# A change to a kernel

A Trainium2 kernel in raw Bass. Each change is traced through the code before it is run; then its result is given, and at the end why.

## The inputs

From the reference program:

~~~python
kernel_name = 'mk_cond_resid_d4_seqx_r2_0e01d8'
~~~

The reference program's inputs, by name, type and shape:

~~~text
x: float32 [128, 128, 512]
itok_B_0_7: int32 [128]
condB_deltat: float32 [128]
itok_B_0_63: int32 [128]
itok_B_0_8: int32 [128]
L0_cond_weight: float32 [8, 512, 512]
L0_cond_bias: float32 [8, 512]
L1_cond_amplitudes: float32 [64]
L1_cond_frequencies: float32 [64]
L2_cond_W: float32 [64, 512, 512]
L2_cond_b: float32 [64, 512]
L3_cond_W1: float32 [10, 512, 128]
L3_cond_b1: float32 [10, 128]
L3_cond_W2: float32 [10, 128, 512]
L3_cond_b2: float32 [10, 512]
L3_cond_gamma: float32 [10, 512]
L3_cond_beta: float32 [10, 512]
~~~

## The kernel

This version passes the check below.

~~~python
import concourse.bass as bass
from concourse import mybir
from contextlib import ExitStack
fp32 = mybir.dt.float32
fp32r = mybir.dt.float32r
i32 = mybir.dt.int32
ALU = mybir.AluOpType
ACT = mybir.ActivationFunctionType
LN_EPS = 1e-5
PI = 3.14159265358979
PI_BELOW = 3.1415925
TWO_PI = (6.28125, 1.9350051879882812e-3, 3.0199159819388e-7)
ROUND = 12582912.0
def conditioned_residual_stack(
    nc: bass.Bass,
    xT: bass.AP,
    subject: bass.AP,
    category: bass.AP,
    language: bass.AP,
    delta_t: bass.AP,
    W0T: bass.AP,
    b0: bass.AP,
    amp_tok: bass.AP,
    freq_tok: bass.AP,
    W2: bass.AP,
    b2: bass.AP,
    W1: bass.AP,
    b1T: bass.AP,
    Wup: bass.AP,
    bup: bass.AP,
    gamma: bass.AP,
    beta: bass.AP,
    out: bass.AP,
):
    B, P, C, N = xT.shape
    S, D = b0.shape
    K = b2.shape[0]
    L, A = b1T.shape[1], b1T.shape[0]
    SOON, LATER = 8, B // 4
    XB, WB, BB, X3B, OB = 4, 3, 2, 4, 3
    LAST = B - 1
    WD = C * D
    PERIOD, AHEAD = 12, 4
    ctx = ExitStack()
    with ctx:
        def sb(name, shape, dt=fp32):
            return ctx.enter_context(nc.sbuf_tensor(name, shape, dt))
        def pb(name, shape):
            return ctx.enter_context(nc.psum_tensor(name, shape, fp32))
        def sem(name):
            return ctx.enter_context(nc.semaphore(name))
        wup_sb = sb("wup_sb", [A, L * D])
        bup_sb = sb("bup_sb", [P, L * D])
        gamma_sb = sb("gamma_sb", [P, L * D])
        beta_sb = sb("beta_sb", [P, L * D])
        b1_sb = sb("b1_sb", [A, L])
        ident = sb("ident", [P, P])
        signed_swap = sb("signed_swap", [N, N])
        ids = sb("ids", [1, 6 * B], i32)
        cos1 = sb("cos1", [N, B])
        sin1 = sb("sin1", [N, B])
        eps = sb("eps", [N, 1])
        minus_half = sb("minus_half", [N, 1])
        w0_in = sb("w0_in", [P, WD])
        b0_in = sb("b0_in", [P, D])
        w0_hi = sb("w0_hi", [P, WD], fp32r)
        w0_lo = sb("w0_lo", [P, WD], fp32r)
        b0_sb = sb("b0_sb", [P, D])
        x_in = [sb(f"x_in{i}", [P, C * N]) for i in range(XB)]
        x_hi = [sb(f"x_hi{i}", [P, C * N], fp32r) for i in range(2)]
        x_lo = [sb(f"x_lo{i}", [P, C * N], fp32r) for i in range(2)]
        w2_in = [sb(f"w2_in{i}", [P, WD]) for i in range(WB)]
        w2_hi = sb("w2_hi", [P, WD], fp32r)
        w2_lo = sb("w2_lo", [P, WD], fp32r)
        b2_in = [sb(f"b2_in{i}", [P, D]) for i in range(BB)]
        w1_in = [sb(f"w1_in{i}", [P, C * A]) for i in range(2)]
        x1 = sb("x1", [N, D])
        mix = sb("mix", [N, N])
        x2T_hi = sb("x2T_hi", [P, C * N], fp32r)
        x2T_lo = sb("x2T_lo", [P, C * N], fp32r)
        x3 = [sb(f"x3_{i}", [N, D]) for i in range(X3B)]
        x3b = [sb(f"x3b{i}", [N, D]) for i in range(2)]
        x3T = sb("x3T", [P, C * N])
        hT = sb("hT", [A, N])
        yb = [sb(f"yb{i}", [N, D]) for i in range(OB)]
        stats = sb("stats", [N, 6])
        mean_var = sb("mean_var", [N, 2])
        var_eps = sb("var_eps", [N, 1])
        rstd = sb("rstd", [N, 1])
        ps_l0 = pb("ps_l0", [N, D])
        ps_mix = pb("ps_mix", [P, C * N])
        ps_l2 = pb("ps_l2", [N, D])
        ps_x3T = pb("ps_x3T", [P, C * N])
        ps_y = [pb(f"ps_y{i}", [N, D]) for i in range(2)]
        ps_hT = pb("ps_hT", [A, N])
        ps_diag = pb("ps_diag", [N, N])
        stats_cols = sb("stats_cols", [P, 16])
        icols = stats_cols[:, 8:12].bitcast(i32)
        cols = stats_cols[:, 0:5]
        dt_col, amp_col, freq_col = (stats_cols[:, n:n + 1] for n in (5, 6, 7))
        key_col, rank, earlier = (stats_cols[:, n:n + 1] for n in (12, 13, 14))
        irows = x3[0][:, 0:2 * B].bitcast(i32)
        place_row = x3[0][:, 2 * B:3 * B]
        subject_row = x3[0][:, 3 * B:4 * B]
        key_row = x3T[:, 0:B]
        compared = x3T[:, B:2 * B]
        same = x3T[:, 2 * B:3 * B]
        dt_wide = x3T[:, 3 * B:4 * B]
        onehot = hT[:, :]
        reached = mix[:, :]
        ang, turns, angle_sin, angle_cos = (x1[:, n * B:(n + 1) * B] for n in range(4))
        dt_sb, power, sine, cosine = (x3[X3B - 1][:, n * B:(n + 1) * B] for n in range(4))
        small_loaded = sem("small_loaded")
        bup_loaded = sem("bup_loaded")
        wup_loaded = sem("wup_loaded")
        b1_loaded = sem("b1_loaded")
        beta_loaded = sem("beta_loaded")
        gamma_loaded = sem("gamma_loaded")
        w0_loaded = sem("w0_loaded")
        x_loaded = [sem(f"x_loaded{i}") for i in range(XB)]
        w2_loaded = [sem(f"w2_loaded{i}") for i in range(WB)]
        b2_loaded = [sem(f"b2_loaded{i}") for i in range(BB)]
        w1_loaded = [sem(f"w1_loaded{i}") for i in range(2)]
        out_stored = [sem(f"out_stored{i}") for i in range(OB)]
        zeroed = sem("zeroed")
        consts_made = sem("consts_made")
        places_made = sem("places_made")
        onehot_made = sem("onehot_made")
        sorted_done = sem("sorted_done")
        ids_made = sem("ids_made")
        dt_made = sem("dt_made")
        power_made = sem("power_made")
        chained = sem("chained")
        angles_reduced = sem("angles_reduced")
        trig_made = sem("trig_made")
        coef_made = sem("coef_made")
        w0_folded = sem("w0_folded")
        w0_hi_made = [sem(f"w0_hi_made{half}") for half in range(2)]
        w0_lo_made = sem("w0_lo_made")
        b0_made = sem("b0_made")
        x_hi_made = sem("x_hi_made")
        x_lo_made = sem("x_lo_made")
        l0_done = sem("l0_done")
        mix_done = sem("mix_done")
        l2_hi_done = sem("l2_hi_done")
        l2_done = sem("l2_done")
        x3T_done = sem("x3T_done")
        hT_done = sem("hT_done")
        up_done = sem("up_done")
        x1_made = sem("x1_made")
        diag_made = sem("diag_made")
        mix_made = sem("mix_made")
        x2T_hi_made = sem("x2T_hi_made")
        x2T_lo_made = sem("x2T_lo_made")
        w2_folded = sem("w2_folded")
        w2_hi_made = sem("w2_hi_made")
        w2_lo_made = sem("w2_lo_made")
        x3_made = sem("x3_made")
        x3T_made = sem("x3T_made")
        hT_made = sem("hT_made")
        x3bias_made = sem("x3bias_made")
        x3beta_made = sem("x3beta_made")
        y_made = sem("y_made")
        stats_made = sem("stats_made")
        mean_made = sem("mean_made")
        var_eps_made = sem("var_eps_made")
        rstd_made = sem("rstd_made")
        scaled_made = sem("scaled_made")
        out_made = sem("out_made")
        block = ctx.enter_context(nc.Block())
        def sample_of(eng, s):
            return eng.value_load(ids[0:1, bass.ds(s, 1)], min_val=0, max_val=B - 1)
        def subject_of(eng, s):
            return eng.value_load(ids[0:1, bass.ds(B + s, 1)], min_val=0, max_val=S - 1)
        def category_of(eng, s):
            return eng.value_load(ids[0:1, bass.ds(2 * B + s, 1)], min_val=0, max_val=K - 1)
        def language_of(eng, s):
            return eng.value_load(ids[0:1, bass.ds(3 * B + s, 1)], min_val=0, max_val=L - 1)
        def is_first(eng, s):
            return eng.value_load(ids[0:1, bass.ds(4 * B + s, 1)], min_val=0, max_val=1)
        def ordinal_of(eng, s):
            return eng.value_load(ids[0:1, bass.ds(5 * B + s, 1)], min_val=1, max_val=S)
        def diagonal_of(tile):
            return bass.AP(tile[:, :].tensor, 0, [[WD, P], [D + P, C], [1, P]])
        def landed(s, n):
            return 16 * (s // n + 1)
        halves = (slice(0, WD // 2), slice(WD // 2, WD))
        @block.sync
        def _(sp):
            sp.dma_start(irows[:, B:2 * B], subject.partition_broadcast(P)).then_inc(small_loaded, 16)
            for n, ids_dram in enumerate((subject, category, language)):
                sp.dma_start(icols[:, n + 1:n + 2], ids_dram.rearrange("a b -> b a")).then_inc(small_loaded, 16)
            sp.dma_start(dt_col, delta_t.rearrange("a b -> b a")).then_inc(small_loaded, 16)
            sp.dma_start(amp_col, amp_tok).then_inc(small_loaded, 16)
            sp.dma_start(freq_col, freq_tok).then_inc(small_loaded, 16)
            sp.dma_start(b1_sb[:, :], b1T).then_inc(b1_loaded, 16)
            sp.dma_start(bup_sb[:, :], bup.rearrange("l d -> (l d)").partition_broadcast(P)).then_inc(bup_loaded, 16)
            sp.sem_inc(w0_lo_made, 2)
            sp.sem_inc(b0_made, 1)
            sp.wait_ge(ids_made, 2)
            def loads_of(j, s, n):
                return (s - j) * (16 // n) + 16 * (j // n) + 16
            def fetch_w0(sub):
                sp.dma_start(w0_in[:, :], W0T[bass.ds(sub, 1)].rearrange("o p c d -> p (o c d)")).then_inc(w0_loaded, 16)
                sp.dma_start(b0_in[:, :], b0[bass.ds(sub, 1)].rearrange("o d -> (o d)").partition_broadcast(P))\
                    .then_inc(w0_loaded, 16)
            def load_w0(s):
                first, sub, ordinal = is_first(sp, s), subject_of(sp, s), ordinal_of(sp, s)
                with sp.If(first):
                    sp.wait_ge(w0_lo_made, 2 * ordinal)
                    sp.wait_ge(b0_made, ordinal)
                    fetch_w0(sub)
            def load_x(s, k, j):
                if k >= XB:
                    sp.wait_ge(x_lo_made, s - XB + 1)
                sp.dma_start(x_in[j % XB][:, :], xT[bass.ds(sample_of(sp, s), 1)].rearrange("o p c n -> p (o c n)"))\
                    .then_inc(x_loaded[j % XB], 16)
            def load_w2(s, k, j):
                cat = category_of(sp, s)
                if k >= WB:
                    sp.wait_ge(w2_lo_made, 2 * s - 2 * WB + 2)
                sp.dma_start(w2_in[j % WB][:, :], W2[bass.ds(cat, 1)].rearrange("o p c d -> p (o c d)"))\
                    .then_inc(w2_loaded[j % WB], 16)
            def load_b2(s, k, j):
                cat = category_of(sp, s)
                if k >= BB:
                    sp.wait_ge(x3_made, s - BB + 1)
                sp.dma_start(b2_in[j % BB][:, :], b2[bass.ds(cat, 1)].rearrange("o d -> (o d)").partition_broadcast(P))\
                    .then_inc(b2_loaded[j % BB], 16)
            def load_w1(s, k, j):
                lang = language_of(sp, s)
                if k >= 2:
                    sp.wait_ge(hT_done, s - 1)
                sp.dma_start(w1_in[j % 2][:, :], W1[:, bass.ds(lang, 1)].rearrange("p o c a -> p (o c a)"))\
                    .then_inc(w1_loaded[j % 2], 16)
            def store_out(s, j):
                sample = sample_of(sp, s)
                sp.wait_ge(out_made, s + 1)
                sp.dma_start(out[bass.ds(sample, 1)].rearrange("o n d -> n (o d)"), yb[j % OB][:, :])\
                    .then_inc(out_stored[j % OB], 16)
            load_x(0, 0, 0)
            fetch_w0(subject_of(sp, 0))
            load_w2(0, 0, 0)
            load_b2(0, 0, 0)
            load_x(1, 1, 1)
            load_w2(1, 1, 1)
            load_w1(0, 0, 0)
            load_b2(1, 1, 1)
            load_x(2, 2, 2)
            load_w0(1)
            sp.dma_start(wup_sb[:, :], Wup.rearrange("p l d -> p (l d)")).then_inc(wup_loaded, 16)
            load_w2(2, 2, 2)
            load_w1(1, 1, 1)
            sp.dma_start(beta_sb[:, :], beta.rearrange("l d -> (l d)").partition_broadcast(P)).then_inc(beta_loaded, 16)
            load_x(3, 3, 3)
            load_w0(2)
            sp.dma_start(gamma_sb[:, :], gamma.rearrange("l d -> (l d)").partition_broadcast(P))\
                .then_inc(gamma_loaded, 16)
            load_w0(3)
            def step(s, k, j):
                if k < LAST - 2:
                    load_w2(s + 3, k + 3, j + 3)
                if k < LAST - 1:
                    load_b2(s + 2, k + 2, j + 2)
                if k >= 2:
                    store_out(s - 2, j - 2)
                if k < LAST - 3:
                    load_x(s + 4, k + 4, j + 4)
                    load_w0(s + 4)
                if k < LAST - 1:
                    load_w1(s + 2, k + 2, j + 2)
            for s in range(AHEAD):
                step(s, s, s)
            with nc.Fori(AHEAD, B - AHEAD - PERIOD + 1, PERIOD, engines=[sp.engine]) as i:
                for j in range(PERIOD):
                    step(i + j, PERIOD, AHEAD + j)
            for s in range(B - AHEAD, B):
                step(s, s, s)
            for s in range(B - 2, B):
                store_out(s, s)
            for b in range(OB):
                sp.wait_ge(out_stored[b], 16 * ((B - b + OB - 1) // OB))
        @block.gpsimd
        def _(pool):
            pool.iota(icols[:, 0:1], pattern=[[0, 1]], base=0, channel_multiplier=1).then_inc(places_made, 1)
            pool.iota(irows[:, 0:B], pattern=[[1, B]], base=0, channel_multiplier=0).then_inc(places_made, 1)
            pool.memset(ident[:, :], 0.0).then_inc(zeroed, 1)
            pool.memset(signed_swap[:, :], 0.0).then_inc(zeroed, 1)
            pool.memset(minus_half[:, :], -0.5).then_inc(zeroed, 1)
            pool.memset(eps[:, :], LN_EPS).then_inc(zeroed, 1)
            pool.wait_ge(zeroed, 4)
            pool.affine_select(out=ident[:, :], in_=ident[:, :], compare_op=ALU.not_equal, fill=1.0,
                               base=0, pattern=[[-1, P]], channel_multiplier=1).then_inc(consts_made, 1)
            pairs = signed_swap[:, :].rearrange("p (f e) -> p e f", e=2)
            pool.affine_select(out=pairs[:, 1], in_=pairs[:, 1], compare_op=ALU.not_equal, fill=1.0,
                               base=0, pattern=[[-2, N // 2]], channel_multiplier=1).then_inc(consts_made, 1)
            pool.affine_select(out=pairs[:, 0], in_=pairs[:, 0], compare_op=ALU.not_equal, fill=-1.0,
                               base=-1, pattern=[[-2, N // 2]], channel_multiplier=1).then_inc(consts_made, 1)
            pool.wait_ge(dt_made, 1)
            for places in (slice(0, SOON), slice(SOON, LATER)):
                pool.tensor_tensor(power[:, places], amp_col.broadcast_to([N, places.stop - places.start]),
                                   dt_sb[:, places], ALU.pow).then_inc(power_made, 1)
            pool.wait_ge(consts_made, 3)
            def fold_w0(s):
                if s == 0:
                    pool.wait_ge(w0_loaded, 32)
                    pool.tensor_tensor(diagonal_of(w0_in), diagonal_of(w0_in),
                                       ident[:, :].unsqueeze(1).broadcast_to([P, C, P]), ALU.add).then_inc(w0_folded, 1)
                    return
                first = is_first(pool, s)
                with pool.If(first):
                    ordinal = ordinal_of(pool, s)
                    pool.wait_ge(w0_loaded, 32 * ordinal)
                    pool.tensor_tensor(diagonal_of(w0_in), diagonal_of(w0_in),
                                       ident[:, :].unsqueeze(1).broadcast_to([P, C, P]), ALU.add).then_inc(w0_folded, 1)
            def fold_w2(s):
                pool.wait_ge(w2_loaded[s % WB], landed(s, WB))
                pool.tensor_tensor(diagonal_of(w2_in[s % WB]), diagonal_of(w2_in[s % WB]),
                                   ident[:, :].unsqueeze(1).broadcast_to([P, C, P]), ALU.add).then_inc(w2_folded, 1)
            def rest_of_x(s):
                pool.wait_ge(x_hi_made, s + 1)
                pool.tensor_tensor(x_lo[s % 2][:, :], x_in[s % XB][:, :], x_hi[s % 2][:, :].bitcast(fp32),
                                   ALU.subtract).then_inc(x_lo_made, 1)
            def inverse_deviation(s):
                pool.wait_ge(mean_made, s + 1)
                pool.tensor_tensor(var_eps[:, :], mean_var[:, 1:2], eps[:, :], ALU.add).then_inc(var_eps_made, 1)
                if s >= 1:
                    pool.wait_ge(out_made, s)
                pool.wait_ge(var_eps_made, s + 1)
                pool.tensor_tensor(rstd[:, :], var_eps[:, :], minus_half[:, :], ALU.pow).then_inc(rstd_made, 1)
            def add_up_bias(s, lang):
                pool.wait_ge(x3_made, s + 1)
                if s >= 2:
                    pool.wait_ge(y_made, s - 1)
                pool.tensor_tensor(x3b[s % 2][:, :], x3[s % X3B][:, :], bup_sb[:, bass.ds(lang * D, D)], ALU.add)\
                    .then_inc(x3bias_made, 1)
            def add_beta(s, lang):
                pool.wait_ge(x3T_done, s + 1)
                pool.wait_ge(x3bias_made, s + 1)
                pool.tensor_tensor(x3[s % X3B][:, :], x3[s % X3B][:, :], beta_sb[:, bass.ds(lang * D, D)], ALU.add)\
                    .then_inc(x3beta_made, 1)
            pool.wait_ge(ids_made, 2)
            rest_of_x(0)
            fold_w0(0)
            fold_w2(0)
            rest_of_x(1)
            fold_w2(1)
            fold_w0(1)
            fold_w0(2)
            pool.tensor_tensor(power[:, LATER:], amp_col.broadcast_to([N, B - LATER]), dt_sb[:, LATER:], ALU.pow)\
                .then_inc(power_made, 1)
            pool.wait_ge(bup_loaded, 16)
            for s in range(B):
                if s >= 2:
                    inverse_deviation(s - 2)
                if s < LAST - 1:
                    pool.wait_ge(w2_lo_made, 2 * s + 2)
                    rest_of_x(s + 2)
                    fold_w2(s + 2)
                lang = language_of(pool, s)
                add_up_bias(s, lang)
                if s == 0:
                    pool.wait_ge(beta_loaded, 16)
                add_beta(s, lang)
                if s < LAST - 2:
                    fold_w0(s + 3)
            inverse_deviation(LAST - 1)
            inverse_deviation(LAST)
        @block.scalar
        def _(act):
            act.wait_ge(angles_reduced, 1)
            act.activation(sine, angle_sin, ACT.Sin).then_inc(trig_made, 1)
            act.wait_ge(angles_reduced, 2)
            act.activation(cosine, angle_cos, ACT.Sin).then_inc(trig_made, 1)
            act.wait_ge(coef_made, 2)
            act.wait_ge(consts_made, 3)
            def make_diag(s):
                if s >= 1:
                    act.wait_ge(mix_made, s)
                act.activation(ps_diag[:, :], ident[:, :], ACT.Copy, scale=cos1[:, s:s + 1]).then_inc(diag_made, 1)
            def round_x(s):
                if s >= 2:
                    act.wait_ge(l0_done, s - 1)
                act.wait_ge(x_loaded[s % XB], landed(s, XB))
                act.activation(x_hi[s % 2][:, :], x_in[s % XB][:, :], ACT.Copy).then_inc(x_hi_made, 1)
            def convert_w0():
                for n, half in enumerate(halves):
                    act.activation(w0_hi[:, half], w0_in[:, half], ACT.Copy).then_inc(w0_hi_made[n], 1)
                act.activation(b0_sb[:, :], b0_in[:, :], ACT.Copy).then_inc(b0_made, 1)
            def round_w0(s):
                if s == 0:
                    act.wait_ge(w0_folded, 1)
                    convert_w0()
                    return
                first = is_first(act, s)
                with act.If(first):
                    ordinal = ordinal_of(act, s)
                    act.wait_ge(w0_folded, ordinal)
                    act.wait_ge(l0_done, s)
                    act.wait_ge(x1_made, s)
                    convert_w0()
            def round_w2(s, n):
                if n == 0:
                    act.wait_ge(w2_folded, s + 1)
                    if s >= 1:
                        act.wait_ge(w2_lo_made, 2 * s)
                        act.wait_ge(l2_hi_done, s)
                act.activation(w2_hi[:, halves[n]], w2_in[s % WB][:, halves[n]], ACT.Copy).then_inc(w2_hi_made, 1)
            def round_x2T(s):
                if s >= 1:
                    act.wait_ge(l2_done, s)
                act.wait_ge(mix_done, s + 1)
                act.activation(x2T_hi[:, :], ps_mix[:, :], ACT.Copy).then_inc(x2T_hi_made, 1)
            def relu_hT(s, lang):
                if s >= 1:
                    act.wait_ge(up_done, s)
                act.wait_ge(hT_done, s + 1)
                act.activation(hT[:, :], ps_hT[:, :], ACT.Relu, bias=b1_sb[:, bass.ds(lang, 1)]).then_inc(hT_made, 1)
            def copy_x3T(s):
                if s >= 1:
                    act.wait_ge(hT_done, s)
                act.wait_ge(x3T_done, s + 1)
                act.activation(x3T[:, :], ps_x3T[:, :], ACT.Copy).then_inc(x3T_made, 1)
            round_x(0)
            round_w0(0)
            make_diag(0)
            round_w2(0, 0)
            round_w2(0, 1)
            round_x(1)
            round_x2T(0)
            round_w0(1)
            make_diag(1)
            act.wait_ge(b1_loaded, 16)
            for s in range(B):
                if s >= 1:
                    relu_hT(s - 1, language_of(act, s - 1))
                if s < LAST - 1:
                    round_x(s + 2)
                    if s == X3B - 1:
                        act.wait_ge(coef_made, 4)
                    make_diag(s + 2)
                if s < LAST:
                    round_w2(s + 1, 0)
                    round_w2(s + 1, 1)
                copy_x3T(s)
                if s < LAST - 1:
                    round_w0(s + 2)
                if s < LAST:
                    round_x2T(s + 1)
            relu_hT(LAST, language_of(act, LAST))
        @block.vector
        def _(dve):
            chain = [0]
            def link(ins):
                chain[0] += 1
                ins.then_inc(chained, 1)
                dve.wait_ge(chained, chain[0])
            dve.wait_ge(small_loaded, 16 * 7)
            dve.wait_ge(places_made, 2)
            link(dve.tensor_copy(cols[:, 0:4], icols[:, :]))
            link(dve.tensor_copy(place_row, irows[:, 0:B]))
            link(dve.tensor_copy(subject_row, irows[:, B:2 * B]))
            link(dve.scalar_tensor_tensor(out=key_row, in0=subject_row, scalar=float(B), in1=place_row,
                                          op0=ALU.mult, op1=ALU.add))
            link(dve.scalar_tensor_tensor(out=key_col, in0=cols[:, 1:2], scalar=float(B), in1=cols[:, 0:1],
                                          op0=ALU.mult, op1=ALU.add))
            link(dve.tensor_scalar(compared, key_row, key_col, None, ALU.is_lt))
            link(dve.tensor_reduce(rank, compared, mybir.AxisListType.X, ALU.add))
            dve.tensor_scalar(onehot, place_row, rank, None, ALU.is_equal).then_inc(onehot_made, 1)
            dve.tensor_copy(dt_wide, dt_col.broadcast_to([P, P])).then_inc(onehot_made, 1)
            dve.tensor_scalar(reached, place_row, rank, None, ALU.is_ge).then_inc(onehot_made, 1)
            link(dve.tensor_scalar(compared, place_row, cols[:, 0:1], None, ALU.is_lt))
            link(dve.tensor_scalar(same, subject_row, cols[:, 1:2], None, ALU.is_equal))
            link(dve.tensor_tensor(same, same, compared, ALU.mult))
            link(dve.tensor_reduce(earlier, same, mybir.AxisListType.X, ALU.add))
            dve.tensor_scalar(cols[:, 4:5], earlier, 0.0, None, ALU.is_equal).then_inc(onehot_made, 1)
            dve.wait_ge(sorted_done, 1)
            dve.tensor_copy(ids[:, 0:4 * B], ps_l0[0:1, :]).then_inc(ids_made, 1)
            dve.tensor_copy(ids[:, 4 * B:6 * B], ps_l2[0:1, 0:2 * B]).then_inc(ids_made, 1)
            dve.tensor_copy(dt_sb, ps_mix[:, 0:B]).then_inc(dt_made, 1)
            dve.wait_ge(dt_made, 1)
            link(dve.tensor_scalar(ang, dt_sb, freq_col, None, ALU.mult))
            for red, shift in ((angle_sin, 0.0), (angle_cos, 0.25)):
                link(dve.tensor_scalar(turns, ang, 0.5 / PI, shift, ALU.mult, ALU.add))
                link(dve.tensor_scalar(turns, turns, ROUND, None, ALU.add))
                link(dve.tensor_scalar(turns, turns, ROUND, None, ALU.subtract))
                link(dve.scalar_tensor_tensor(out=red, in0=turns, scalar=-TWO_PI[0], in1=ang,
                                              op0=ALU.mult, op1=ALU.add))
                for part in TWO_PI[1:]:
                    link(dve.scalar_tensor_tensor(out=red, in0=turns, scalar=-part, in1=red,
                                                  op0=ALU.mult, op1=ALU.add))
                link(dve.tensor_scalar(red, red, shift * 2 * PI, None, ALU.add))
                dve.tensor_scalar(red, red, PI_BELOW, -PI_BELOW, ALU.min, ALU.max).then_inc(angles_reduced, 1)
            def coefficients(places):
                dve.tensor_tensor(sin1[:, places], power[:, places], sine[:, places], ALU.mult).then_inc(coef_made, 1)
                link(dve.tensor_tensor(cosine[:, places], power[:, places], cosine[:, places], ALU.mult))
                dve.tensor_scalar(cos1[:, places], cosine[:, places], 1.0, None, ALU.add).then_inc(coef_made, 1)
            dve.wait_ge(power_made, 1)
            dve.wait_ge(trig_made, 2)
            coefficients(slice(0, SOON))
            dve.wait_ge(coef_made, 2)
            dve.wait_ge(consts_made, 3)
            def make_mix(s):
                if s >= 1:
                    dve.wait_ge(mix_done, s)
                dve.wait_ge(diag_made, s + 1)
                dve.scalar_tensor_tensor(out=mix[:, :], in0=signed_swap[:, :], scalar=sin1[:, s:s + 1],
                                         in1=ps_diag[:, :], op0=ALU.mult, op1=ALU.add).then_inc(mix_made, 1)
            def split_w0(ordinal):
                for n, half in enumerate(halves):
                    dve.wait_ge(w0_hi_made[n], ordinal)
                    dve.tensor_tensor(w0_lo[:, half], w0_in[:, half], w0_hi[:, half].bitcast(fp32),
                                      ALU.subtract).then_inc(w0_lo_made, 1)
            def rest_of_w0(s):
                if s == 0:
                    split_w0(1)
                    return
                first = is_first(dve, s)
                with dve.If(first):
                    ordinal = ordinal_of(dve, s)
                    dve.wait_ge(l0_done, s)
                    split_w0(ordinal)
            def rest_of_w2(s, n):
                half = halves[n]
                if s >= 1 and n == 0:
                    dve.wait_ge(l2_done, s)
                dve.wait_ge(w2_hi_made, 2 * s + n + 1)
                dve.tensor_tensor(w2_lo[:, half], w2_in[s % WB][:, half], w2_hi[:, half].bitcast(fp32),
                                  ALU.subtract).then_inc(w2_lo_made, 1)
            def finish_l0(s):
                if s >= 1:
                    dve.wait_ge(mix_done, s)
                dve.wait_ge(l0_done, s + 1)
                dve.tensor_tensor(x1[:, :], ps_l0[:, :], b0_sb[:, :], ALU.add).then_inc(x1_made, 1)
            def rest_of_x2T(s):
                if s >= 1:
                    dve.wait_ge(l2_done, s)
                dve.wait_ge(x2T_hi_made, s + 1)
                dve.tensor_tensor(x2T_lo[:, :], ps_mix[:, :], x2T_hi[:, :].bitcast(fp32), ALU.subtract)\
                    .then_inc(x2T_lo_made, 1)
            def finish_l2(s):
                dve.wait_ge(b2_loaded[s % BB], landed(s, BB))
                dve.wait_ge(l2_done, s + 1)
                dve.tensor_tensor(x3[s % X3B][:, :], ps_l2[:, :], b2_in[s % BB][:, :], ALU.add).then_inc(x3_made, 1)
            def statistics(s):
                y = ps_y[s % 2]
                dve.wait_ge(x3bias_made, s + 1)
                dve.wait_ge(up_done, s + 1)
                dve.tensor_tensor(y[:, :], y[:, :], x3b[s % 2][:, :], ALU.add).then_inc(y_made, 1)
                dve.wait_ge(y_made, s + 1)
                dve.bn_stats(stats[:, :], y[:, :]).then_inc(stats_made, 1)
                dve.wait_ge(stats_made, s + 1)
                dve.bn_aggr(mean_var[:, :], stats[:, :]).then_inc(mean_made, 1)
            def centre(s):
                lang = language_of(dve, s)
                y = ps_y[s % 2]
                dve.wait_ge(mean_made, s + 1)
                dve.scalar_tensor_tensor(out=y[:, :], in0=y[:, :], scalar=mean_var[:, 0:1],
                                         in1=gamma_sb[:, bass.ds(lang * D, D)],
                                         op0=ALU.subtract, op1=ALU.mult).then_inc(scaled_made, 1)
            def finish_norm(s):
                if s >= OB:
                    dve.wait_ge(out_stored[s % OB], landed(s, OB) - 16)
                dve.wait_ge(x3beta_made, s + 1)
                dve.wait_ge(scaled_made, s + 1)
                dve.wait_ge(rstd_made, s + 1)
                dve.scalar_tensor_tensor(out=yb[s % OB][:, :], in0=ps_y[s % 2][:, :], scalar=rstd[:, 0:1],
                                         in1=x3[s % X3B][:, :], op0=ALU.mult, op1=ALU.add).then_inc(out_made, 1)
            make_mix(0)
            rest_of_w0(0)
            finish_l0(0)
            rest_of_w0(1)
            for s in range(B):
                rest_of_x2T(s)
                rest_of_w2(s, 0)
                rest_of_w2(s, 1)
                if s < LAST:
                    make_mix(s + 1)
                if s == 2:
                    dve.wait_ge(gamma_loaded, 16)
                if s >= 2:
                    centre(s - 2)
                finish_l2(s)
                if s >= 2:
                    finish_norm(s - 2)
                if s < LAST:
                    finish_l0(s + 1)
                if s == X3B - 2:
                    dve.wait_ge(power_made, 3)
                    coefficients(slice(SOON, B))
                    dve.wait_ge(coef_made, 4)
                if s >= 1:
                    statistics(s - 1)
                if s < LAST - 1:
                    rest_of_w0(s + 2)
            centre(LAST - 1)
            finish_norm(LAST - 1)
            statistics(LAST)
            centre(LAST)
            finish_norm(LAST)
        @block.tensor
        def _(pe):
            pe.wait_ge(onehot_made, 4)
            for n in range(4):
                pe.matmul(ps_l0[0:1, n * B:(n + 1) * B], cols[:, n:n + 1], onehot, start=True, stop=True)
            pe.matmul(ps_l2[0:1, 0:B], cols[:, 4:5], onehot, start=True, stop=True)
            pe.matmul(ps_l2[0:1, B:2 * B], cols[:, 4:5], reached, start=True, stop=True)
            pe.matmul(ps_mix[:, 0:B], dt_wide, onehot, start=True, stop=True).then_inc(sorted_done, 1)
            pe.wait_ge(ids_made, 2)
            def l0_front(s, ordinal):
                pe.wait_ge(w0_hi_made[0], ordinal)
                pe.wait_ge(w0_hi_made[1], ordinal)
                if s >= 1:
                    pe.wait_ge(x1_made, s)
                pe.wait_ge(x_hi_made, s + 1)
                for c in range(C):
                    pe.matmul(ps_l0[:, :], x_hi[s % 2][:, c * N:(c + 1) * N], w0_hi[:, c * D:(c + 1) * D],
                              start=(c == 0), stop=False)
                pe.wait_ge(x_lo_made, s + 1)
                for c in range(C // 2):
                    pe.matmul(ps_l0[:, :], x_lo[s % 2][:, c * N:(c + 1) * N], w0_hi[:, c * D:(c + 1) * D],
                              start=False, stop=False)
            def l0_back(s, ordinal):
                for c in range(C // 2, C):
                    pe.matmul(ps_l0[:, :], x_lo[s % 2][:, c * N:(c + 1) * N], w0_hi[:, c * D:(c + 1) * D],
                              start=False, stop=False)
                pe.wait_ge(b0_made, ordinal + 1)
                pe.wait_ge(w0_lo_made, 2 * ordinal + 2)
                for c in range(C):
                    mm = pe.matmul(ps_l0[:, :], x_hi[s % 2][:, c * N:(c + 1) * N], w0_lo[:, c * D:(c + 1) * D],
                                   start=False, stop=(c == C - 1))
                mm.then_inc(l0_done, 1)
            def rotate(s):
                if s >= 1:
                    pe.wait_ge(x2T_lo_made, s)
                pe.wait_ge(mix_made, s + 1)
                pe.wait_ge(x1_made, s + 1)
                for c in range(C):
                    mm = pe.matmul(ps_mix[:, c * N:(c + 1) * N], x1[:, c * P:(c + 1) * P], mix[:, :],
                                   start=True, stop=True)
                mm.then_inc(mix_done, 1)
            def l2(s):
                if s >= 1:
                    pe.wait_ge(x3_made, s)
                pe.wait_ge(w2_hi_made, 2 * s + 2)
                pe.wait_ge(x2T_hi_made, s + 1)
                for c in range(C):
                    pe.matmul(ps_l2[:, :], x2T_hi[:, c * N:(c + 1) * N], w2_hi[:, c * D:(c + 1) * D],
                              start=(c == 0), stop=False)
                pe.wait_ge(x2T_lo_made, s + 1)
                for c in range(C):
                    mm = pe.matmul(ps_l2[:, :], x2T_lo[:, c * N:(c + 1) * N], w2_hi[:, c * D:(c + 1) * D],
                                   start=False, stop=False)
                mm.then_inc(l2_hi_done, 1)
                for c in range(C):
                    if c in (0, C // 2):
                        pe.wait_ge(w2_lo_made, 2 * s + 1 + c // (C // 2))
                    mm = pe.matmul(ps_l2[:, :], x2T_hi[:, c * N:(c + 1) * N], w2_lo[:, c * D:(c + 1) * D],
                                   start=False, stop=(c == C - 1))
                mm.then_inc(l2_done, 1)
            def transpose_x3(s):
                if s >= 1:
                    pe.wait_ge(x3T_made, s)
                pe.wait_ge(x3_made, s + 1)
                for c in range(C):
                    mm = pe.transpose(ps_x3T[:, c * N:(c + 1) * N], x3[s % X3B][:, c * P:(c + 1) * P], ident[:, :])
                mm.then_inc(x3T_done, 1)
            def down(s):
                pe.wait_ge(w1_loaded[s % 2], landed(s, 2))
                if s >= 1:
                    pe.wait_ge(hT_made, s)
                pe.wait_ge(x3T_made, s + 1)
                for c in range(C):
                    mm = pe.matmul(ps_hT[:, :], w1_in[s % 2][:, c * A:(c + 1) * A], x3T[:, c * N:(c + 1) * N],
                                   start=(c == 0), stop=(c == C - 1))
                mm.then_inc(hT_done, 1)
            def up(s, lang):
                if s >= 2:
                    pe.wait_ge(out_made, s - 1)
                pe.wait_ge(hT_made, s + 1)
                pe.matmul(ps_y[s % 2][:, :], hT[:, :], wup_sb[:, bass.ds(lang * D, D)], start=True, stop=True)\
                    .then_inc(up_done, 1)
            pe.wait_ge(dt_made, 1)
            pe.wait_ge(consts_made, 3)
            l0_front(0, 1)
            l0_back(0, 1)
            rotate(0)
            for s in range(B):
                if s < LAST:
                    ordinal = ordinal_of(pe, s + 1)
                    l0_front(s + 1, ordinal)
                l2(s)
                lang_before = language_of(pe, s - 1) if s >= 1 else None
                if s < LAST:
                    l0_back(s + 1, ordinal)
                transpose_x3(s)
                if s == 1:
                    pe.wait_ge(wup_loaded, 16)
                if s >= 1:
                    up(s - 1, lang_before)
                if s < LAST:
                    rotate(s + 1)
                down(s)
            up(LAST, language_of(pe, LAST))
def kernel(**inputs):
    import numpy as _np
    import concourse.bacc as _bacc
    from concourse import mybir as _mybir
    from concourse.bass_utils import run_bass_kernel_spmd as _run
    a = {name: _np.asarray(v) for name, v in inputs.items()}
    x = a["x"]
    B, N, D = x.shape
    P = 128
    C = D // P
    def feature_major(w):
        n, _, cols = w.shape
        return w.reshape(n, C, P, cols).transpose(0, 2, 1, 3)
    arrays = {
        "xT": feature_major(x.transpose(0, 2, 1)),
        "subject": a["itok_B_0_7"].reshape(1, B),
        "category": a["itok_B_0_63"].reshape(1, B),
        "language": a["itok_B_0_8"].reshape(1, B),
        "delta_t": a["condB_deltat"].reshape(1, B),
        "W0T": feature_major(a["L0_cond_weight"].transpose(0, 2, 1)),
        "b0": a["L0_cond_bias"],
        "amp_tok": _np.repeat(a["L1_cond_amplitudes"], 2).reshape(N, 1),
        "freq_tok": _np.repeat(a["L1_cond_frequencies"], 2).reshape(N, 1),
        "W2": feature_major(a["L2_cond_W"]),
        "b2": a["L2_cond_b"],
        "W1": feature_major(a["L3_cond_W1"]).transpose(1, 0, 2, 3),
        "b1T": a["L3_cond_b1"].transpose(1, 0),
        "Wup": a["L3_cond_W2"].transpose(1, 0, 2),
        "bup": a["L3_cond_b2"],
        "gamma": a["L3_cond_gamma"],
        "beta": a["L3_cond_beta"],
    }
    nc = _bacc.Bacc("TRN2", target_bir_lowering=False, num_devices=1,
                     dynamic_dma_scratch_size=1024)
    args = []
    for name in arrays:
        arrays[name] = _np.ascontiguousarray(arrays[name])
        args.append(nc.dram_tensor(name, arrays[name].shape, _mybir.dt.from_np(arrays[name].dtype),
                                   kind="ExternalInput").ap())
    args.append(nc.dram_tensor("out", (B, N, D), fp32, kind="ExternalOutput").ap())
    conditioned_residual_stack(nc, *args)
    r = _run(nc, [arrays], core_ids=[0])
    return r.results[0]["out"]
~~~

## The check

Each version is built for the chip and then run in the instruction-level simulator with its race detector on. The run must end, and the outputs must be finite and agree with the reference within bounds. A version can fail by a data race, a semaphore race, a deadlock, NaN or inf, wrong values, a read of memory that it has not written, or a refusal by the build. The simulator fills memory that was never written with NaN and refuses most reads of bytes that still belong to an earlier tile.

## Change 1, to the kernel above

~~~diff
--- before.py
+++ after.py
@@ -136,7 +136,7 @@
         coef_made = sem("coef_made")
         w0_folded = sem("w0_folded")
         w0_hi_made = [sem(f"w0_hi_made{half}") for half in range(2)]
-        w0_lo_made = sem("w0_lo_made")
+        w0_lo_made = [sem(f"w0_lo_made{half}") for half in range(2)]
         b0_made = sem("b0_made")
         x_hi_made = sem("x_hi_made")
         x_lo_made = sem("x_lo_made")
@@ -195,7 +195,8 @@
             sp.dma_start(freq_col, freq_tok).then_inc(small_loaded, 16)
             sp.dma_start(b1_sb[:, :], b1T).then_inc(b1_loaded, 16)
             sp.dma_start(bup_sb[:, :], bup.rearrange("l d -> (l d)").partition_broadcast(P)).then_inc(bup_loaded, 16)
-            sp.sem_inc(w0_lo_made, 2)
+            sp.sem_inc(w0_lo_made[0], 1)
+            sp.sem_inc(w0_lo_made[1], 1)
             sp.sem_inc(b0_made, 1)
             sp.wait_ge(ids_made, 2)
             def loads_of(j, s, n):
@@ -207,7 +208,7 @@
             def load_w0(s):
                 first, sub, ordinal = is_first(sp, s), subject_of(sp, s), ordinal_of(sp, s)
                 with sp.If(first):
-                    sp.wait_ge(w0_lo_made, 2 * ordinal)
+                    sp.wait_ge(w0_lo_made[1], ordinal)
                     sp.wait_ge(b0_made, ordinal)
                     fetch_w0(sub)
             def load_x(s, k, j):
@@ -383,22 +384,22 @@
                     act.wait_ge(l0_done, s - 1)
                 act.wait_ge(x_loaded[s % XB], landed(s, XB))
                 act.activation(x_hi[s % 2][:, :], x_in[s % XB][:, :], ACT.Copy).then_inc(x_hi_made, 1)
-            def convert_w0():
+            def convert_w0(s):
                 for n, half in enumerate(halves):
                     act.activation(w0_hi[:, half], w0_in[:, half], ACT.Copy).then_inc(w0_hi_made[n], 1)
+                if s >= 1:
+                    act.wait_ge(x1_made, s)
                 act.activation(b0_sb[:, :], b0_in[:, :], ACT.Copy).then_inc(b0_made, 1)
-            def round_w0(s):
+            def round_w0(s, first):
                 if s == 0:
                     act.wait_ge(w0_folded, 1)
-                    convert_w0()
+                    convert_w0(s)
                     return
-                first = is_first(act, s)
                 with act.If(first):
                     ordinal = ordinal_of(act, s)
                     act.wait_ge(w0_folded, ordinal)
                     act.wait_ge(l0_done, s)
-                    act.wait_ge(x1_made, s)
-                    convert_w0()
+                    convert_w0(s)
             def round_w2(s, n):
                 if n == 0:
                     act.wait_ge(w2_folded, s + 1)
@@ -422,13 +423,13 @@
                 act.wait_ge(x3T_done, s + 1)
                 act.activation(x3T[:, :], ps_x3T[:, :], ACT.Copy).then_inc(x3T_made, 1)
             round_x(0)
-            round_w0(0)
+            round_w0(0, None)
             make_diag(0)
             round_w2(0, 0)
             round_w2(0, 1)
             round_x(1)
             round_x2T(0)
-            round_w0(1)
+            round_w0(1, is_first(act, 1))
             make_diag(1)
             act.wait_ge(b1_loaded, 16)
             for s in range(B):
@@ -442,9 +443,10 @@
                 if s < LAST:
                     round_w2(s + 1, 0)
                     round_w2(s + 1, 1)
+                first = is_first(act, s + 2) if s < LAST - 1 else None
                 copy_x3T(s)
                 if s < LAST - 1:
-                    round_w0(s + 2)
+                    round_w0(s + 2, first)
                 if s < LAST:
                     round_x2T(s + 1)
             relu_hT(LAST, language_of(act, LAST))
@@ -510,12 +512,11 @@
                 for n, half in enumerate(halves):
                     dve.wait_ge(w0_hi_made[n], ordinal)
                     dve.tensor_tensor(w0_lo[:, half], w0_in[:, half], w0_hi[:, half].bitcast(fp32),
-                                      ALU.subtract).then_inc(w0_lo_made, 1)
-            def rest_of_w0(s):
+                                      ALU.subtract).then_inc(w0_lo_made[n], 1)
+            def rest_of_w0(s, first):
                 if s == 0:
                     split_w0(1)
                     return
-                first = is_first(dve, s)
                 with dve.If(first):
                     ordinal = ordinal_of(dve, s)
                     dve.wait_ge(l0_done, s)
@@ -567,19 +568,22 @@
                 dve.scalar_tensor_tensor(out=yb[s % OB][:, :], in0=ps_y[s % 2][:, :], scalar=rstd[:, 0:1],
                                          in1=x3[s % X3B][:, :], op0=ALU.mult, op1=ALU.add).then_inc(out_made, 1)
             make_mix(0)
-            rest_of_w0(0)
+            rest_of_w0(0, None)
             finish_l0(0)
-            rest_of_w0(1)
+            rest_of_w0(1, is_first(dve, 1))
             for s in range(B):
                 rest_of_x2T(s)
                 rest_of_w2(s, 0)
                 rest_of_w2(s, 1)
                 if s < LAST:
                     make_mix(s + 1)
+                first = is_first(dve, s + 1) if 1 <= s < LAST else None
                 if s == 2:
                     dve.wait_ge(gamma_loaded, 16)
                 if s >= 2:
                     centre(s - 2)
+                if 1 <= s < LAST:
+                    rest_of_w0(s + 1, first)
                 finish_l2(s)
                 if s >= 2:
                     finish_norm(s - 2)
@@ -591,8 +595,6 @@
                     dve.wait_ge(coef_made, 4)
                 if s >= 1:
                     statistics(s - 1)
-                if s < LAST - 1:
-                    rest_of_w0(s + 2)
             centre(LAST - 1)
             finish_norm(LAST - 1)
             statistics(LAST)
@@ -608,12 +610,12 @@
             pe.matmul(ps_mix[:, 0:B], dt_wide, onehot, start=True, stop=True).then_inc(sorted_done, 1)
             pe.wait_ge(ids_made, 2)
             def l0_front(s, ordinal):
-                pe.wait_ge(w0_hi_made[0], ordinal)
-                pe.wait_ge(w0_hi_made[1], ordinal)
                 if s >= 1:
                     pe.wait_ge(x1_made, s)
                 pe.wait_ge(x_hi_made, s + 1)
                 for c in range(C):
+                    if c in (0, C // 2):
+                        pe.wait_ge(w0_hi_made[c // (C // 2)], ordinal)
                     pe.matmul(ps_l0[:, :], x_hi[s % 2][:, c * N:(c + 1) * N], w0_hi[:, c * D:(c + 1) * D],
                               start=(c == 0), stop=False)
                 pe.wait_ge(x_lo_made, s + 1)
@@ -625,8 +627,9 @@
                     pe.matmul(ps_l0[:, :], x_lo[s % 2][:, c * N:(c + 1) * N], w0_hi[:, c * D:(c + 1) * D],
                               start=False, stop=False)
                 pe.wait_ge(b0_made, ordinal + 1)
-                pe.wait_ge(w0_lo_made, 2 * ordinal + 2)
                 for c in range(C):
+                    if c in (0, C // 2):
+                        pe.wait_ge(w0_lo_made[c // (C // 2)], ordinal + 1)
                     mm = pe.matmul(ps_l0[:, :], x_hi[s % 2][:, c * N:(c + 1) * N], w0_lo[:, c * D:(c + 1) * D],
                                    start=False, stop=(c == C - 1))
                 mm.then_inc(l0_done, 1)
@@ -685,12 +688,12 @@
             l0_front(0, 1)
             l0_back(0, 1)
             rotate(0)
+            ordinal = ordinal_of(pe, 1)
             for s in range(B):
+                lang_before = language_of(pe, s - 1) if s >= 1 else None
                 if s < LAST:
-                    ordinal = ordinal_of(pe, s + 1)
                     l0_front(s + 1, ordinal)
                 l2(s)
-                lang_before = language_of(pe, s - 1) if s >= 1 else None
                 if s < LAST:
                     l0_back(s + 1, ordinal)
                 transpose_x3(s)
@@ -700,6 +703,8 @@
                     up(s - 1, lang_before)
                 if s < LAST:
                     rotate(s + 1)
+                if s < LAST - 1:
+                    ordinal = ordinal_of(pe, s + 2)
                 down(s)
             up(LAST, language_of(pe, LAST))
 def kernel(**inputs):
~~~

### Trace

**Step 1. The hunks.**
- `w0_lo_made` becomes two semaphores, one per half of `w0_lo`. SP seeds each with 1 in place of 2 on the single one.
- `load_w0` waits on `w0_lo_made[1]` at `ordinal`. It guards the refill of `w0_in`.
- ACT `convert_w0(s)`: the `x1_made` wait moves between the `w0_hi` writes and the `b0_sb` write.
- ACT `round_w0(s, first)`: the flag is loaded by the caller, before `copy_x3T(s)`.
- DVE `split_w0` increments `w0_lo_made[n]`. `rest_of_w0(s+1)` moves from the end of trip s-1 to the middle of trip s, after `centre(s - 2)` and before `finish_l2(s)`.
- PE `l0_front` waits on `w0_hi_made` per half inside the matmul loop. `l0_back` does the same with `w0_lo_made`.
- PE loads `ordinal` one trip early and `lang_before` before `l0_front`.

**Step 2. Values of the split semaphore.** After SP's `sem_inc`, each half stands at 1. DVE's `split_w0(1)` brings each to 2, and PE's sample 0 waits for `ordinal + 1` = 2. That needs both increments, in either order, and no third can exist yet: the next DVE one follows `dve.wait_ge(l0_done, s)`. For ordinal 2, SP waits for `w0_lo_made[1]` >= 2, which is ordinal 1's second half. DVE then raises both to 3, and PE waits for 3. For the last ordinal k the value is k+1 on both. Samples that are not first wait for the same ordinal again and find it met. No wait can be satisfied by a wrong increment.

**Step 3. Does SP's single wait cover both halves' reads of `w0_in`?** Half 0 reads `w0_in[:, half]` and increments `[0]`, which SP no longer watches. Half 1 is issued after it on the same DVE queue. The Trainium skill's vector engine page says a DVE op does not start until the previous one's pipe has emptied, and the tensor engine page calls that queue strict FIFO. The stale-read warning there is about read-after-write on one engine; here the hazard is a finished read against a later DMA write. Half 1's completion therefore comes after half 0's reads. The DMA follows a semaphore carried by half 1 itself, not by a trailing sequencer instruction. The protection is thinner than a count of two, but it holds.

**Step 4. ACT writes `w0_hi` before `x1_made`.** Readers of the old `w0_hi` are PE's `l0_front` and `l0_back`, and DVE's `split_w0`. `act.wait_ge(l0_done, s)` comes after all PE matmuls of sample s-1. PE had waited for both `w0_lo_made` halves before its last matmuls, so DVE's reads are included. `x1_made` protected only `b0_sb`, read by `finish_l0(s-1)`, and the wait still stands directly before that write. For s = 0 nothing has read `b0_sb`, so the skipped wait is harmless. PE still needs `b0_made` at `ordinal + 1` before `l0_done`, hence `finish_l0` reads the fresh bias.

**Step 5. PE halves.** `ps_l0` holds four rows of B across D columns; with B = 128, D = 512 and C = 4. `halves` cuts at 2·D columns, so c = 0,1 use half 0 and c = 2,3 use half 1. The waits occur at c = 0 (index 0) and c = 2 (index 1). The `x_lo` matmuls come after both `w0_hi` waits. The `start=True` matmul still follows `x1_made` at s, so the old `ps_l0` has been read. For `w0_lo`, the same indices match `split_w0`.

**Step 6. DVE coverage after the move.** Before, s+2 ran over 2..LAST for s = 0..LAST-2. Now s+1 runs over 2..LAST for s = 1..LAST-1. Sample 1 stays in the prologue. `first` is loaded with `s + 1` under the same condition. The write of `w0_lo` follows `l0_done` at s, so sample s-1's matmuls are finished.

**Step 7. Can the delayed split deadlock through Pool?** Pool trip s ends in `fold_w0(s + 3)`. Its load may wait in SP for sample s+2's split, now in the middle of DVE trip s+1. Before that point DVE needs:
- in trip s, `finish_norm(s-2)`: `rstd` and beta for s-2 are already issued by Pool;
- in trip s, `statistics(s-1)`: its `x3b` comes from Pool trip s-1;
- in trip s+1, `rest_of_x2T(s+1)`, `rest_of_w2(s+1)`, `make_mix(s+2)`: ACT trip s gives these, from `w2_folded` for s+1 and PE's `rotate(s+1)`;
- `centre(s-1)`: only `mean_made`.

`finish_norm(s-1)`, which would need Pool trip s+1, lies after the moved call. No cycle closes here.

**Step 8. Through SP.** `load_w0(s + 4)` in step s may hold SP until DVE trip s+2's middle. Already issued by then: `w2` for s+2 (step s-1; s+3 too), `b2` for s+2, `x` for s+4, and `w1` for s+1. Missing is `w1` for s+2, needed by `down(s+2)` at the end of PE trip s+2. The split needs only `l0_done` s+3, from PE trip s+1. `finish_norm(s-1)` in DVE trip s+1 needs the store of s-4, issued in step s-2. This is free of a cycle.

**Step 9. First trips.** SP's `load_w0(3)` may wait for sample 2's split in DVE trip 1. Loaded already are x 0-3, w2 0-2, b2 0-1, w1 0-1, wup, beta and gamma. DVE trip 0 needs b2 0. ACT trip 0 reaches `round_w0(2)` and `round_x2T(1)` after `copy_x3T(0)`. PE trip 0 gives `rotate(1)` and `l0_done` = 2. Pool's waiting `fold_w0(3)` comes after x_lo 2 and w2 fold 2. At the last trip, sample LAST is split in DVE trip LAST-1, and PE's `l0_back(LAST)` in PE trip LAST-1 follows `l2(LAST-1)`, whose inputs `rest_of_x2T(LAST-1)` and `rest_of_w2(LAST-1)` precede the split in DVE order. It completes.

**Step 10. ACT inside the moved wait.** `x1_made` at s comes from `finish_l0(s-1)` in DVE trip s-2, while ACT waits in its own trip s-2. DVE gets there without sample s's `w0_hi`, because the split of s lies in DVE trip s-1. No loop forms.

**Step 11. Register loads.** PE: `ordinal_of(pe, 1)` precedes trip 0, and trip s loads s+2 after `l0_back(s+1)` has used the old value. Trip LAST-2 loads LAST. `ids` is complete through `ids_made` 2 on PE; ACT reaches its loads after `coef_made`, which follows the `ids` copies in DVE's order. The flags are loaded outside their `If`, on the same engine. `lang_before` is only loaded earlier. One semaphore more still fits.

**Step 12. Weighing.** No fault was found. The riskiest new access is SP's refill of `w0_in` behind `sp.wait_ge(w0_lo_made[1], ordinal)`, closed by the in-order halves in `split_w0`. The later DVE split is next, closed by its place before `finish_norm(s - 2)`. The forecast is a pass.

Verdict before the run: it passes the check (chance of passing: 90 in 100).

### Result

The version passed the check. It also gave the right result on a Trainium2 chip.

## Why change 1 passed

A near version deadlocked:

~~~text
DeadlockException: Deadlock detected!
simulate(): machine quiescent with 16 timeline(s) still parked — deadlock:
  Core 0: DVE waits for ACT, ACT waits for PE, PE waits for DVE.
  The program has branches, so an instruction said to be still to come may never run.
  Core 0: DVE is stuck at I-19190 (TensorTensor, kernel.py:514): w0_hi_made0 (Sem134) is 1 and must be >= 2. ACT I-11339 (Activation, kernel.py:389) would add 1, but comes 6 instructions after I-11325, where ACT is stuck; 112 more instructions would add to it.
  Core 0: ACT is stuck at I-11325 (Activation, kernel.py:424): x3T_done (Sem145) is 13 and must be >= 14. PE I-28736 (Matmult, kernel.py:669) would add 1, but comes 3
~~~

From that version to this one:

~~~diff
--- before.py
+++ after.py
@@ -578,11 +578,11 @@
                 if s < LAST:
                     make_mix(s + 1)
-                first = is_first(dve, s + 2) if s < LAST - 1 else None
+                first = is_first(dve, s + 1) if 1 <= s < LAST else None
                 if s == 2:
                     dve.wait_ge(gamma_loaded, 16)
                 if s >= 2:
                     centre(s - 2)
-                if s < LAST - 1:
-                    rest_of_w0(s + 2, first)
+                if 1 <= s < LAST:
+                    rest_of_w0(s + 1, first)
                 finish_l2(s)
                 if s >= 2:
~~~

The easiest break is the moved `rest_of_w0`, because `split_w0` waits on `w0_hi_made[n]` ahead of `finish_l2(s)`. ACT raises that semaphore for sample t in `round_w0(t, first)`, issued in its trip t-2 after `copy_x3T(t - 2)`. That copy needs PE's `transpose_x3(t - 2)`, which needs `x3_made` from DVE's `finish_l2(t - 2)`.

With `rest_of_w0(s + 1, first)`, t is s+1. The `finish_l2` needed is that of s-1, already issued in the previous DVE trip, so the chain runs backward.

The near version called `rest_of_w0(s + 2, first)` at the same place, so t-2 was s. DVE waited for a value that depended on its own next call. The message fits s = 13: ACT stands at `copy_x3T(13)` with `x3T_done` 13 and 14 needed, while DVE wants `w0_hi_made0` at 2 for sample 15. The message breaks off before PE's wait; by the code it is likely `x3_made` at 14. The cycle needs a first-of-subject sample, since `If(first)` skips the wait otherwise.

The starting kernel also split s+2 in trip s, but after `finish_l2(s)`; that order protected it. The deciding rule comes from the code: each queue runs in order, and a wait must not precede the work that leads to its increment. The message confirms it.

The trace in hindsight. The forecast was right, but no step followed the chain from `finish_l2` through `copy_x3T` to `w0_hi_made`. Steps 6, 9 and 10 place the calls correctly without closing it.

Step 8 is false in "The split needs only `l0_done` s+3": it also needs `w0_hi_made[0]` and `[1]` at the ordinal, from ACT trip s+1 after `copy_x3T(s + 1)`, hence after `finish_l2(s + 1)`, one DVE trip before the split.

Step 12 is false in "closed by its place before `finish_norm(s - 2)`": the near version kept its split in that same place and deadlocked. The place closes the cycle through Pool; the index s+1 closes the one through ACT.

Step 3 is false in "does not start until the previous one's pipe has emptied": the vector page says an op that is not held starts earlier, and these halves start in the same quadrants. The simulator pass and one right chip run show no race met there, not a general guarantee. The pass settles the deadlock doubts of steps 7 to 10 for these inputs.

To carry over. When a conditional wait is moved ahead of other work on an in-order queue, follow its increment back through each engine, for the exact sample index, and check that the chain ends in work issued before the wait.
